# A change to a kernel

A Trainium2 kernel in raw Bass. Each change is traced through the code before it is run; then its result is given, and at the end why.

## The inputs

From the reference program:

~~~python
kernel_name = 'mk_gnn_resnorm_d1_gnn_r32_53ad30'
_drawn_inputs = setup_inputs
def setup_inputs(seed: int=0):
    np.random.seed(seed)
    _w = jnp.asarray
    def _rec_inputs():
        import jax
        import jax.numpy as jnp
        _gk = jax.random.key(seed)
        x = -0.0005121 + 1.001 * jax.random.normal(jax.random.fold_in(_gk, 1), (3125, 64), jnp.float32)
        _s = jax.random.randint(jax.random.fold_in(_gk, 2), (25000,), 0, 3125, jnp.int32)
        _d = jax.random.randint(jax.random.fold_in(_gk, 3), (25000,), 0, 3125, jnp.int32)
        _loop = jnp.arange(3125, dtype=jnp.int32)
        src = jnp.concatenate([_s, _d, _loop])
        dst = jnp.concatenate([_d, _s, _loop])
        _o = jnp.argsort(dst, stable=True)
        src = src[_o]
        dst = dst[_o]
        edge_weight1 = 0.000614103 + 0.999867 * jax.random.normal(jax.random.fold_in(_gk, 12), (53125, 1), jnp.float32)
        return (x, src, dst, edge_weight1)
    x, src, dst, edge_weight1 = _rec_inputs()
    def _L0_gnn_setup():
        import jax, jax.numpy as jnp
        import numpy as np
        N_NODES = 50000
        N_EDGES = 25000
        IN_C, HID_C, OUT_C = (64, 128, 64)
        def _mp_layer(x, src, dst, edge_attr, W, b):
            n = x.shape[0]
            loops = jnp.arange(n, dtype=src.dtype)
            src2 = jnp.concatenate([src, loops])
            dst2 = jnp.concatenate([dst, loops])
            ea2 = jnp.concatenate([edge_attr, jnp.zeros((n, edge_attr.shape[1]), dtype=edge_attr.dtype)], axis=0)
            x_i = x[dst2]
            x_j = x[src2]
            msg = jnp.concatenate([x_i, x_j, ea2], axis=1) @ W + b
            agg = jax.ops.segment_sum(msg, dst2, num_segments=n)
            return jax.nn.relu(agg)
        key = jax.random.key(seed)
        k = jax.random.split(key, 8)
        x = jax.random.normal(k[0], (N_NODES, IN_C), dtype=jnp.float32)
        edge_index = jax.random.randint(k[1], (2, N_EDGES), 0, N_NODES, dtype=jnp.int64)
        edge_attr = jax.random.normal(k[2], (N_EDGES, 1), dtype=jnp.float32)
        s1 = 1.0 / np.sqrt(2 * IN_C + 1)
        s2 = 1.0 / np.sqrt(2 * HID_C + 1)
        W1 = jax.random.uniform(k[3], (2 * IN_C + 1, HID_C), jnp.float32, -s1, s1)
        b1 = jax.random.uniform(k[4], (HID_C,), jnp.float32, -s1, s1)
        W2 = jax.random.uniform(k[5], (2 * HID_C + 1, OUT_C), jnp.float32, -s2, s2)
        b2 = jax.random.uniform(k[6], (OUT_C,), jnp.float32, -s2, s2)
        return {'x': x, 'edge_index': edge_index, 'edge_attr': edge_attr, 'W1': W1, 'b1': b1, 'W2': W2, 'b2': b2}
    _L0_gnn_all = _L0_gnn_setup()
    _L0_gnn_in = {k: v for k, v in _L0_gnn_all.items() if k in ('W1', 'b1', 'W2', 'b2')}
    del _L0_gnn_all
    return {'x': x, 'src': src, 'dst': dst, 'edge_weight1': edge_weight1, 'L0_gnn_W1': _L0_gnn_in['W1'], 'L0_gnn_b1': _L0_gnn_in['b1'], 'L0_gnn_W2': _L0_gnn_in['W2'], 'L0_gnn_b2': _L0_gnn_in['b2']}
def setup_inputs(seed=0):
    import zlib
    import numpy as np
    out = dict(_drawn_inputs(seed))
    spreads = {}
    factors = {}
    for name, (base, spread) in spreads.items():
        noise = np.random.default_rng([zlib.crc32(name.encode()), seed]).standard_normal(out[name].shape)
        drawn = base * np.exp(spread * noise) if base else spread * noise
        out[name] = jnp.asarray(drawn.astype(out[name].dtype))
    for name, factor in factors.items():
        out[name] = (out[name] * factor).astype(out[name].dtype)
    return out
~~~

## The kernel

This version passes the check below. Lines that stand in the diff are not repeated here, as marked.

~~~python
import concourse.bass as bass
from concourse import mybir
from contextlib import ExitStack
FP32 = mybir.dt.float32
BF16 = mybir.dt.bfloat16
I32 = mybir.dt.int32
ALU = mybir.AluOpType
ACT = mybir.ActivationFunctionType
AX = mybir.AxisListType
N = 3125
C = 64
HID = 128
# ... lines 13 to 23 stand in the diff
        def pb(name, shape, dt):
# ... lines 25 to 73 stand in the diff
        h_ready = sem("h_ready")
# ... lines 75 to 241 stand in the diff
    from concourse import mybir as _mybir
    from concourse.bass_utils import run_bass_kernel_spmd as _run
    nc = _bacc.Bacc("TRN2", target_bir_lowering=False, num_devices=1)
    E = src.shape[0]
# ... lines 246 to 253 stand in the diff
        args.append(nc.dram_tensor(f"in_{name}", a.shape, _mybir.dt.from_np(a.dtype), kind="ExternalInput").ap())
    out = nc.dram_tensor("out_0", [N, C], _mybir.dt.float32, kind="ExternalOutput").ap()
    gnn(nc, *args, out, E)
    r = _run(nc, [arrays], core_ids=[0])
    return r.results[0]["out_0"]
~~~

## The check

Each version is built for the chip and then run in the instruction-level simulator with its race detector on. The run must end, and the outputs must be finite and agree with the reference within bounds. A version can fail by a data race, a semaphore race, a deadlock, NaN or inf, wrong values, a read of memory that it has not written, or a refusal by the build. The simulator fills memory that was never written with NaN and refuses most reads of bytes that still belong to an earlier tile. The race detector takes semaphore waits and drains, with what follows from them, as order. Queue order serves between TensorE's matmuls and transposes, except in the row-tile case below; on another engine it does not order a compute instruction's write after an earlier compute instruction's read, whatever the distance. It also counts as data races, when nothing orders them, two engines on one PSUM bank and 32-partition quadrant, reads included; two matmuls from different row tiles of one tiling mode into one bank and quadrant; and two Pool instructions in which different Q7 cores both read or both write the same 16 partitions, the cores being counted from each operand's start partition. A wait on an engine's compute instruction covers its earlier compute instructions. Most reads of SBUF or PSUM bytes last written under another tensor's name are refused, padding included.

## Change 1, to the kernel above

~~~diff
--- before.py
+++ after.py
@@ -13,11 +13,21 @@
 Q = 125
 G = N // Q
 EPS = 1e-5
-def gnn(nc, x, edges, edge_attr, W1, b1, W2, b2, out, E):
+SLOTS = 128
+WD = 5
+K = N // WD
+KG = Q // WD
+J = K // Q
+LO = N // G
+PW = 3 * C
+SETS = ((0, 8, 0), (9, 8, 10), (17, 8, 18))
+SINGLE = 8
+KW = 26
+ROUND = 12582912.0
+BATCHES = ((0, 6), (6, 12), (12, 18), (18, 23), (23, 25))
+def gnn(nc, x, dst, edges, edge_attr, W1, b1, W2, b2, out, E):
     EC = E // Q
-    MW = C + 2
-    BANK_GROUPS = 512 // MW
-    NBANK = -(-G // BANK_GROUPS)
+    BG = max(b - a for a, b in BATCHES)
     with ExitStack() as ctx:
         def sb(name, shape, dt):
             return ctx.enter_context(nc.sbuf_tensor(name, shape, dt))
@@ -25,49 +35,120 @@
             return ctx.enter_context(nc.psum_tensor(name, shape, dt))
         def sem(name):
             return ctx.enter_context(nc.semaphore(name))
-        z_dram = nc.dram_tensor("z_scratch", [N, C], FP32, kind="Internal").ap()
+        z3_dram = nc.dram_tensor("z3_scratch", [N, PW], BF16, kind="Internal").ap()
+        se_dram = nc.dram_tensor("se_scratch", [N], FP32, kind="Internal").ap()
         w1c = sb("w1c", [128, HID], FP32)
         bw1 = sb("bw1", [2, HID], FP32)
         w2c = sb("w2c", [HID, 2 * C], FP32)
         bw2 = sb("bw2", [2, C], FP32)
         ident = sb("ident", [128, 128], FP32)
+        iota2 = sb("iota2", [128, SLOTS, 2], BF16)
+        thr = sb("thr", [Q, J], FP32)
+        ones = sb("ones", [Q, EC], BF16)
         x_nat = sb("x_nat", [Q, G, C], FP32)
         base = sb("base", [Q, G, C], FP32)
+        stats = sb("stats", [Q, G, 2], FP32)
+        adj = sb("adj", [128, G * G * Q + 1], BF16)
+        adj4 = adj[:, 0:G * G * Q].rearrange("p (g h e) -> p g h e", g=G, h=G)
+        free = [G * G * Q]
+        def tail(shape, dt):
+            n = 1
+            for s in shape[1:]:
+                n *= s
+            n *= 2 if dt in (FP32, I32) else 1
+            free[0] -= n + n % 2
+            ap = adj[0:shape[0], free[0] - free[0] % 2:free[0] - free[0] % 2 + n]
+            free[0] -= free[0] % 2
+            if dt is not BF16:
+                ap = ap.bitcast(dt)
+            if len(shape) == 3:
+                ap = ap.rearrange("p (a b) -> p a b", a=shape[1])
+            return ap
+        x_lo = tail([LO, G, C], FP32)
+        x_rest = tail([LO, G, C], FP32)
+        x_rest2 = tail([LO, G, C], FP32)
+        samp = tail([Q, 1], I32)
+        samp_b = tail([Q, Q], FP32)
+        junk = tail([Q, EC], BF16)
+        cnt1 = tail([Q, J], FP32)
+        cnt2 = tail([Q, J], FP32)
+        row_idx = tail([Q, J], I32)
+        off_idx = tail([Q, J], I32)
+        rows = tail([Q, J, EC], I32)
+        pairs = tail([Q, J, 2 * SLOTS], I32)
+        attrs = tail([Q, J, SLOTS], FP32)
+        lo_q = tail([Q, J, SLOTS], FP32)
+        lo_f = tail([Q, J, SLOTS], FP32)
+        hi_f = tail([Q, J, SLOTS], FP32)
+        d_f = tail([Q, J, SLOTS], FP32)
+        w_f = tail([Q, J, SLOTS], FP32)
+        p_f = tail([Q, J, SLOTS], FP32)
+        m_f = tail([Q, J, SLOTS], FP32)
+        key_f = tail([Q, J, SLOTS], FP32)
+        se_w = tail([Q, J, WD], FP32)
+        se_junk = tail([Q, J * WD, SLOTS], BF16)
+        assert free[0] >= 13 * G * Q
+        keyl = sb("keyl", [128, G, KW], BF16)
+        keyr = sb("keyr", [128, G, KW], BF16)
+        ohl = [sb(f"ohl{s}", [128, 5 if s == 0 else 4, SLOTS, 2], BF16) for s in range(3)]
+        ohr = [sb(f"ohr{s}", [128, 5 if s == 0 else 4, G * WD, 2], BF16) for s in range(3)]
+        parts = sb("parts", [LO, G * (PW + 1)], BF16)
+        x3 = parts[:, :].rearrange("p (h c) -> p h c", h=G)
+        z3 = parts[:, 0:G * PW].rearrange("p (h c) -> p h c", h=G)
+        s_sum = sb("s_sum", [Q, C], FP32)
         u = sb("u", [Q, 2 * C], FP32)
-        v = sb("v", [Q, 2], FP32)
         ut = sb("ut", [2 * C, Q], FP32)
         vt = sb("vt", [2, Q], FP32)
         ht = sb("ht", [HID, Q], FP32)
         zs = sb("zs", [Q, 3 * C], FP32)
+        zr = sb("zr", [Q, C], FP32)
+        zp = sb("zp", [Q, PW], BF16)
         t1 = sb("t1", [Q, C], FP32)
+        t2 = sb("t2", [Q, C], FP32)
+        f_o = sb("f_o", [Q, BG, C], FP32)
+        f_p = sb("f_p", [Q, BG, C], FP32)
+        f_e = sb("f_e", [Q, BG, C], FP32)
+        f_v = sb("f_v", [Q, 2, BG, C], FP32)
+        f_m = sb("f_m", [Q, BG], FP32)
+        f_s = sb("f_s", [Q, BG], FP32)
+        f_l = sb("f_l", [Q, BG], FP32)
+        f_bn = sb("f_bn", [Q, BG, 6], FP32)
+        f_mv = sb("f_mv", [Q, BG, 2], FP32)
+        f_r = sb("f_r", [Q, BG], FP32)
+        pset = [pb(f"pset{s}", [128, 2, 512], FP32) for s in range(3)]
+        acc = pb("acc", [128, 512], FP32)
         dense = pb("dense", [128, 512], FP32)
-        g_edges = sb("g_edges", [Q, EC, 2], I32)
-        g_attr = sb("g_attr", [Q, EC], FP32)
-        g_iota = sb("g_iota", [Q, N], FP32)
-        g_onehot = sb("g_onehot", [Q, N], FP32)
-        g_idx = sb("g_idx", [Q, 1], I32)
-        g_msg = sb("g_msg", [Q, MW], FP32)
-        g_dst = sb("g_dst", [Q, 1], FP32)
-        g_zero = sb("g_zero", [1, 512], FP32)
-        g_sum = sb("g_sum", [Q, G, MW], FP32)
-        g_acc = [pb(f"g_acc{b}", [128, 512], FP32) for b in range(NBANK)]
-        f_o = sb("f_o", [Q, G, C], FP32)
-        f_e = sb("f_e", [Q, G, C], FP32)
-        f_m = sb("f_m", [Q, G], FP32)
-        f_s = sb("f_s", [Q, G], FP32)
-        f_l = sb("f_l", [Q, G], FP32)
-        loaded = sem("loaded")
-        x_loaded = sem("x_loaded")
-        gl = sem("g_loaded")
+        def bank2(g):
+            return pset[(g // 2) % 3][:, g % 2, 0:PW]
+        samp_in = sem("samp_in")
+        xlo_in = sem("xlo_in")
+        w_in = sem("w_in")
+        xnat_in = sem("xnat_in")
+        rows_in = [sem(f"rows_in{j}") for j in range(J)]
+        pairs_in = [sem(f"pairs_in{j}") for j in range(J)]
+        attrs_in = [sem(f"attrs_in{j}") for j in range(J)]
+        se_out = sem("se_out")
+        se_in = sem("se_in")
+        z_out = sem("z_out")
+        z_in = sem("z_in")
+        o_out = [sem("o_out0"), sem("o_out1")]
         consts = sem("consts")
-        idx_ready = sem("idx_ready")
-        gathered = [sem(f"gathered{i}") for i in range(2)]
-        attr_ready = [sem(f"attr_ready{i}") for i in range(2)]
-        oh_ready = [sem(f"oh_ready{i}") for i in range(2)]
-        chunk_done = [sem(f"chunk_done{i}") for i in range(2)]
-        dve_chain = sem("dve_chain")
+        sampb_ready = sem("sampb_ready")
+        sampm_ready = sem("sampm_ready")
+        rowidx_ready = sem("rowidx_ready")
+        off_ready = sem("off_ready")
+        key_ready = sem("key_ready")
+        keyt_done = sem("keyt_done")
+        keys_ready = sem("keys_ready")
+        xs_act = sem("xs_act")
+        xs_dve = sem("xs_dve")
+        se_ready = sem("se_ready")
+        dch = sem("dve_chain")
+        oh_ready = [sem(f"oh_ready{s}") for s in range(3)]
+        built = [sem(f"built{s}") for s in range(4)]
+        evac = [sem(f"evac{s}") for s in range(4)]
         acc_done = sem("acc_done")
-        sum_ready = sem("sum_ready")
+        acc_read = sem("acc_read")
         u_ready = sem("u_ready")
         t_ready = sem("t_ready")
         ut_ready = sem("ut_ready")
@@ -75,167 +156,363 @@
         ht_ready = sem("ht_ready")
         zp_ready = sem("zp_ready")
         zs_ready = sem("zs_ready")
-        t1_ready = sem("t1_ready")
+        z3_ready = sem("z3_ready")
         base_ready = sem("base_ready")
-        z_stored = sem("z_stored")
-        fin = sem("fin")
-        fin_act = sem("fin_act")
-        out_stored = sem("out_stored")
+        pch = sem("pool_chain")
+        acc2_done = sem("acc2_done")
+        acc2_read = sem("acc2_read")
+        fch = sem("final_chain")
+        fact = sem("final_act")
+        o_ready = sem("o_ready")
         block = ctx.enter_context(nc.Block())
         @block.sync
         def _(sp):
-            sp.dma_start(w1c[0:C, :], W1[C:2 * C, :]).then_inc(loaded, 16)
-            sp.dma_start(w1c[C:2 * C, :], W1[0:C, :]).then_inc(loaded, 16)
-            sp.dma_start(bw1[0:1, :], b1.rearrange("(a n) -> a n", a=1)).then_inc(loaded, 16)
-            sp.dma_start(bw1[1:2, :], W1[2 * C:2 * C + 1, :]).then_inc(loaded, 16)
-            sp.dma_start(w2c[:, 0:C], W2[HID:2 * HID, :]).then_inc(loaded, 16)
-            sp.dma_start(w2c[:, C:2 * C], W2[0:HID, :]).then_inc(loaded, 16)
-            sp.dma_start(bw2[0:1, :], b2.rearrange("(a n) -> a n", a=1)).then_inc(loaded, 16)
-            sp.dma_start(bw2[1:2, :], W2[2 * HID:2 * HID + 1, :]).then_inc(loaded, 16)
-            sp.dma_start(x_nat[:, :, :], x.rearrange("(g q) c -> q g c", q=Q)).then_inc(x_loaded, 16)
-            sp.dma_start(g_edges[:, :, :], edges[0:E, :].rearrange("(p j) t -> p j t", p=Q)).then_inc(gl, 16)
-            sp.dma_start(g_attr[:, :], edge_attr[0:E].rearrange("(p j) -> p j", p=Q)).then_inc(gl, 16)
-            with sp.Fori(0, G) as g:
-                sp.wait_ge(zs_ready, g + 1)
-                sp.dma_start(z_dram[bass.ds(g * Q, Q), :], zs[:, 0:C]).then_inc(z_stored, 16)
-            sp.wait_ge(fin, 13)
-            sp.dma_start(out.rearrange("(g q) c -> q g c", q=Q), f_e[:, :, :]).then_inc(out_stored, 16)
-            sp.wait_ge(out_stored, 16)
+            sp.dma_start(samp, dst[:, 0:1]).then_inc(samp_in, 16)
+            sp.dma_start(x_lo, x.rearrange("(p h) c -> p h c", p=LO)).then_inc(xlo_in, 16)
+            sp.dma_start(w1c[0:C, :], W1[C:2 * C, :]).then_inc(w_in, 16)
+            sp.dma_start(w1c[C:2 * C, :], W1[0:C, :]).then_inc(w_in, 16)
+            sp.dma_start(bw1[0:1, :], b1.rearrange("(a n) -> a n", a=1)).then_inc(w_in, 16)
+            sp.dma_start(bw1[1:2, :], W1[2 * C:2 * C + 1, :]).then_inc(w_in, 16)
+            sp.dma_start(w2c[:, 0:C], W2[HID:2 * HID, :]).then_inc(w_in, 16)
+            sp.dma_start(w2c[:, C:2 * C], W2[0:HID, :]).then_inc(w_in, 16)
+            sp.dma_start(bw2[0:1, :], b2.rearrange("(a n) -> a n", a=1)).then_inc(w_in, 16)
+            sp.dma_start(bw2[1:2, :], W2[2 * HID:2 * HID + 1, :]).then_inc(w_in, 16)
+            sp.dma_start(x_nat[:, :, :], x.rearrange("(g q) c -> q g c", q=Q)).then_inc(xnat_in, 16)
+            sp.wait_ge(se_ready, J * WD)
+            with nc.allow_non_contiguous_dma(reason="one number per node"):
+                sp.dma_start(se_dram.rearrange("(j p r) -> p j r", p=Q, r=WD), se_w).then_inc(se_out, 16)
+                sp.wait_ge(se_out, 16)
+                sp.dma_start(stats[:, :, 1], se_dram.rearrange("(g q) -> q g", q=Q)).then_inc(se_in, 16)
+            for h in range(G):
+                sp.wait_ge(z3_ready, h + 1)
+                sp.dma_start(z3_dram[h * Q:(h + 1) * Q, :], zp[:, :]).then_inc(z_out, 16)
+            sp.wait_ge(z_out, 16 * G)
+            sp.wait_ge(acc_done, G)
+            sp.dma_start(z3, z3_dram.rearrange("(p h) c -> p h c", p=LO)).then_inc(z_in, 16)
+            for i, (a, b) in enumerate(BATCHES):
+                sp.wait_ge(o_ready, i + 1)
+                sp.dma_start(out[a * Q:b * Q, :].rearrange("(g q) c -> q g c", q=Q),
+                             f_v[:, i % 2, 0:b - a, :]).then_inc(o_out[i % 2], 16)
+            n = len(BATCHES)
+            sp.wait_ge(o_out[0], 16 * (n - n // 2))
+            sp.wait_ge(o_out[1], 16 * (n // 2))
         @block.gpsimd
         def _(gp):
             gp.memset(ident[:, :], 0.0).then_inc(consts, 1)
-            gp.memset(g_zero[:, :], 0.0).then_inc(consts, 1)
-            gp.memset(g_msg[:, C + 1:C + 2], 1.0).then_inc(consts, 1)
-            gp.iota(g_iota[:, :], [[1, N]], base=0, channel_multiplier=0,
+            gp.iota(thr[:, :], [[Q * WD, J]], base=0, channel_multiplier=WD,
                     allow_small_or_imprecise_dtypes=True).then_inc(consts, 1)
-            gp.wait_ge(consts, 4)
+            gp.wait_ge(consts, 2)
             gp.affine_select(out=ident[:, :], in_=ident[:, :], compare_op=ALU.not_equal, fill=1.0,
                              base=0, pattern=[[-1, 128]], channel_multiplier=1).then_inc(consts, 1)
-            gp.wait_ge(gl, 32)
-            for layer, table in ((0, x), (1, z_dram)):
-                if layer:
-                    gp.wait_ge(z_stored, 16 * G)
-                with gp.Fori(0, EC) as c:
-                    gp.wait_ge(chunk_done[layer], c)
-                    gp.tensor_copy(g_idx[:, :], g_edges[:, bass.ds(c, 1), 0]).then_inc(idx_ready, 1)
-                    gp.wait_ge(idx_ready, c + 1 + layer * EC)
-                    gp.tensor_copy(g_msg[:, C:C + 1], g_attr[:, bass.ds(c, 1)]).then_inc(attr_ready[layer], 1)
-                    gp.indirect_dma_start(g_msg[:, 0:C], None, table,
-                                          bass.IndirectOffsetOnAxis(g_idx[:, 0:1], 0)).then_inc(gathered[layer], 16)
-                if layer == 0:
-                    with gp.Fori(0, G) as g:
-                        gp.wait_ge(t1_ready, g + 1)
-                        gp.tensor_tensor(base[:, bass.ds(g, 1), :], t1[:, :].unsqueeze(1), zs[:, 2 * C:3 * C].unsqueeze(1), ALU.add)\
-                          .then_inc(base_ready, 1)
+            gp.memset(ones[:, :], 1.0).then_inc(consts, 1)
+            gp.iota(iota2[:, :, :], [[1, SLOTS], [0, 2]], base=0, channel_multiplier=0,
+                    allow_small_or_imprecise_dtypes=True).then_inc(consts, 1)
+            gp.memset(keyl[:, :, SINGLE + 1:SINGLE + 2], 0.0).then_inc(consts, 1)
+            gp.memset(keyr[:, :, SINGLE + 1:SINGLE + 2], 0.0).then_inc(consts, 1)
+            gp.memset(x3[:, :, PW:PW + 1], 1.0).then_inc(consts, 1)
+            gp.wait_ge(rowidx_ready, 1)
+            for j in range(J):
+                gp.indirect_dma_start(rows[:, j, :], None, dst,
+                                      bass.IndirectOffsetOnAxis(row_idx[:, j:j + 1], 0)).then_inc(rows_in[j], 16)
+            for j in range(J):
+                gp.wait_ge(off_ready, j + 1)
+                gp.indirect_dma_start(pairs[:, j, :], None, edges,
+                                      bass.IndirectOffsetOnAxis(off_idx[:, j:j + 1], 0)).then_inc(pairs_in[j], 16)
+            for j in range(J):
+                gp.indirect_dma_start(attrs[:, j, :], None, edge_attr,
+                                      bass.IndirectOffsetOnAxis(off_idx[:, j:j + 1], 0)).then_inc(attrs_in[j], 16)
+            gp.wait_ge(xnat_in, 16)
+            gp.wait_ge(se_in, 16)
+            n = 0
+            for h in range(G):
+                deg = stats[:, h, 0:1]
+                gp.wait_ge(acc_read, h + 1)
+                if h >= 1:
+                    gp.wait_ge(t_ready, h)
+                gp.tensor_tensor(u[:, 0:C], s_sum[:, :], x_nat[:, h, :], ALU.add)
+                gp.tensor_scalar(u[:, C:2 * C], x_nat[:, h, :], deg, None, ALU.mult).then_inc(u_ready, 1)
+                gp.wait_ge(zs_ready, h + 1)
+                if h >= 1:
+                    gp.wait_ge(z_out, 16 * h)
+                gp.tensor_copy(zp[:, 0:C], zs[:, 0:C]).then_inc(pch, 1)
+                gp.tensor_scalar(t1[:, :], zs[:, C:2 * C], deg, None, ALU.mult).then_inc(pch, 1)
+                gp.wait_ge(pch, n + 1)
+                gp.tensor_tensor(zr[:, :], zs[:, 0:C], zp[:, 0:C], ALU.subtract).then_inc(pch, 1)
+                gp.wait_ge(pch, n + 2)
+                gp.tensor_tensor(t2[:, :], t1[:, :], zs[:, 0:C], ALU.add).then_inc(pch, 1)
+                gp.wait_ge(pch, n + 3)
+                gp.tensor_copy(zp[:, C:2 * C], zr[:, :]).then_inc(pch, 1)
+                gp.wait_ge(pch, n + 4)
+                gp.tensor_tensor(base[:, h, :], t2[:, :], zs[:, 2 * C:3 * C], ALU.add).then_inc(base_ready, 1)
+                gp.wait_ge(pch, n + 5)
+                gp.tensor_tensor(zp[:, 2 * C:3 * C], zr[:, :], zp[:, C:2 * C], ALU.subtract).then_inc(z3_ready, 1)
+                n += 5
         @block.vector
         def _(dve):
             chain = [0]
             def link(ins):
                 chain[0] += 1
-                ins.then_inc(fin, 1)
-                dve.wait_ge(fin, chain[0])
-            dve.wait_ge(consts, 5)
-            dve.wait_ge(gl, 32)
-            for layer in range(2):
-                with dve.Fori(0, EC) as c:
-                    dve.wait_ge(chunk_done[layer], c)
-                    dve.tensor_copy(g_dst[:, :], g_edges[:, bass.ds(c, 1), 1]).then_inc(dve_chain, 1)
-                    dve.wait_ge(dve_chain, c + 1 + layer * EC)
-                    dve.tensor_scalar(g_onehot[:, :], g_iota[:, :], g_dst[:, 0:1], None, ALU.is_equal)\
-                       .then_inc(oh_ready[layer], 1)
-                dve.wait_ge(acc_done, layer + 1)
-                for b in range(NBANK):
-                    n = min(BANK_GROUPS, G - b * BANK_GROUPS)
-                    ins = dve.tensor_copy(g_sum[:, b * BANK_GROUPS:b * BANK_GROUPS + n, :],
-                                          g_acc[b][0:Q, 0:n * MW].rearrange("p (g m) -> p g m", m=MW))
-                ins.then_inc(sum_ready, 1)
-                dve.wait_ge(sum_ready, layer + 1)
-                if layer == 0:
-                    dve.wait_ge(x_loaded, 16)
-                    with dve.Fori(0, G) as g:
-                        dve.wait_ge(base_ready, g)
-                        dve.tensor_scalar(v[:, 0:1], g_sum[:, bass.ds(g, 1), C + 1], 1.0, None, ALU.add)\
-                           .then_inc(u_ready, 1)
-                        dve.tensor_copy(v[:, 1:2], g_sum[:, bass.ds(g, 1), C])
-                        dve.tensor_tensor(u[:, 0:C].unsqueeze(1), g_sum[:, bass.ds(g, 1), 0:C],
-                                          x_nat[:, bass.ds(g, 1), :], ALU.add)
-                        dve.wait_ge(u_ready, 2 * g + 1)
-                        dve.tensor_scalar(u[:, C:2 * C].unsqueeze(1), x_nat[:, bass.ds(g, 1), :], v[:, 0:1], None, ALU.mult)\
-                           .then_inc(u_ready, 1)
-                        dve.wait_ge(zs_ready, g + 1)
-                        dve.scalar_tensor_tensor(out=t1[:, :], in0=dense[0:Q, C:2 * C], scalar=v[:, 0:1],
-                                                 in1=zs[:, 0:C], op0=ALU.mult, op1=ALU.add).then_inc(t1_ready, 1)
-            dve.wait_ge(base_ready, G)
-            bc = lambda t: t[:, :].unsqueeze(2).broadcast_to([Q, G, C])
-            link(dve.tensor_tensor(f_o[:, :, :], g_sum[:, :, 0:C], base[:, :, :], ALU.add))
-            link(dve.tensor_scalar(f_o[:, :, :], f_o[:, :, :], 0.0, None, ALU.max))
-            link(dve.tensor_reduce(f_m[:, :], f_o[:, :, :], AX.X, ALU.max))
-            link(dve.tensor_tensor(f_o[:, :, :], f_o[:, :, :], bc(f_m), ALU.subtract))
-            dve.wait_ge(fin_act, 1)
-            link(dve.tensor_reduce(f_s[:, :], f_e[:, :, :], AX.X, ALU.add))
-            dve.wait_ge(fin_act, 2)
-            link(dve.tensor_tensor(f_o[:, :, :], f_o[:, :, :], bc(f_l), ALU.subtract))
-            link(dve.tensor_tensor(f_o[:, :, :], f_o[:, :, :], x_nat[:, :, :], ALU.add))
-            link(dve.tensor_reduce(f_m[:, :], f_o[:, :, :], AX.X, ALU.add))
-            link(dve.tensor_scalar(f_m[:, :], f_m[:, :], 1.0 / C, None, ALU.mult))
-            link(dve.tensor_tensor(f_o[:, :, :], f_o[:, :, :], bc(f_m), ALU.subtract))
-            dve.wait_ge(fin_act, 3)
-            link(dve.tensor_reduce(f_s[:, :], f_e[:, :, :], AX.X, ALU.add))
-            dve.wait_ge(fin_act, 4)
-            link(dve.reciprocal(f_m[:, :], f_l[:, :]))
-            link(dve.tensor_tensor(f_e[:, :, :], f_o[:, :, :], bc(f_m), ALU.mult))
+                ins.then_inc(dch, 1)
+                dve.wait_ge(dch, chain[0])
+            dve.wait_ge(samp_in, 16)
+            dve.tensor_copy(samp_b, samp.broadcast_to([Q, Q])).then_inc(sampb_ready, 1)
+            dve.wait_ge(sampm_ready, 1)
+            dve.wait_ge(consts, 4)
+            for j in range(J):
+                ins = dve.scalar_tensor_tensor(out=junk[:, 0:Q], in0=acc[0:Q, 0:Q], scalar=thr[:, j:j + 1],
+                                               in1=ones[:, 0:Q], op0=ALU.is_lt, op1=ALU.mult,
+                                               accum_out=cnt1[:, j:j + 1])
+                link(ins)
+            dve.tensor_scalar(row_idx, cnt1, -1.0, 0.0, ALU.add, ALU.max).then_inc(rowidx_ready, 1)
+            dve.wait_ge(xs_act, 1)
+            dve.tensor_tensor(x_rest, x_lo, x3[:, :, 0:C], ALU.subtract).then_inc(xs_dve, 1)
+            for j in range(J):
+                dve.wait_ge(rows_in[j], 16)
+                link(dve.scalar_tensor_tensor(out=junk[:, :], in0=rows[:, j, :], scalar=thr[:, j:j + 1],
+                                              in1=ones[:, :], op0=ALU.is_lt, op1=ALU.mult,
+                                              accum_out=cnt2[:, j:j + 1]))
+                dve.scalar_tensor_tensor(out=off_idx[:, j:j + 1], in0=row_idx[:, j:j + 1], scalar=float(EC),
+                                         in1=cnt2[:, j:j + 1], op0=ALU.mult, op1=ALU.add).then_inc(off_ready, 1)
+            dve.wait_ge(xs_act, 2)
+            dve.tensor_tensor(x3[:, :, 2 * C:PW], x_rest, x3[:, :, C:2 * C], ALU.subtract).then_inc(xs_dve, 1)
+            for j in range(J):
+                dve.wait_ge(pairs_in[j], 16)
+                pv = pairs[:, j, :].rearrange("p (s t) -> p s t", t=2)
+                srcs, dsts = pv[:, :, 0], pv[:, :, 1]
+                dve.tensor_scalar(d_f[:, j, :], dsts, thr[:, j:j + 1], None, ALU.subtract)
+                link(dve.tensor_scalar(lo_q[:, j, :], srcs, 1.0 / G, 0.5 / G - 0.5, ALU.mult, ALU.add))
+                link(dve.tensor_scalar(lo_f[:, j, :], lo_q[:, j, :], ROUND, ROUND, ALU.add, ALU.subtract))
+                dve.scalar_tensor_tensor(out=w_f[:, j, :], in0=d_f[:, j, :], scalar=-float(WD - 1), in1=d_f[:, j, :],
+                                         op0=ALU.add, op1=ALU.mult)
+                link(dve.scalar_tensor_tensor(out=hi_f[:, j, :], in0=lo_f[:, j, :], scalar=-float(G), in1=srcs,
+                                              op0=ALU.mult, op1=ALU.add))
+                dve.tensor_scalar(p_f[:, j, :], w_f[:, j, :], 0.0, 8192.0, ALU.is_gt, ALU.mult)
+                link(dve.scalar_tensor_tensor(out=m_f[:, j, :], in0=hi_f[:, j, :], scalar=float(WD), in1=d_f[:, j, :],
+                                              op0=ALU.mult, op1=ALU.add))
+                dve.tensor_tensor(key_f[:, j, :], m_f[:, j, :], p_f[:, j, :], ALU.add).then_inc(key_ready, 1)
+            def onehots(g, s):
+                w0, n, k0 = SETS[s]
+                n = (n + 1) // 2 + (s == 0)
+                if g >= 1:
+                    dve.wait_ge(built[s], g)
+                    if s == 0:
+                        dve.wait_ge(built[3], g)
+                for oh, key, width in ((ohl, keyl, SLOTS), (ohr, keyr, G * WD)):
+                    ins = dve.tensor_tensor(
+                        out=oh[s][:, :, :, :],
+                        in0=iota2[:, 0:width, :].unsqueeze(1).broadcast_to([128, n, width, 2]),
+                        in1=key[:, g, k0:k0 + 2 * n].rearrange("p (q o k) -> p q o k", o=1, k=2)
+                        .broadcast_to([128, n, width, 2]),
+                        op=ALU.is_equal)
+                ins.then_inc(oh_ready[s], 1)
+            for g in range(2):
+                if g == 0:
+                    dve.wait_ge(keys_ready, 1)
+                    dve.wait_ge(consts, 8)
+                for s in range(3):
+                    onehots(g, s)
+            for j in range(J):
+                dve.wait_ge(attrs_in[j], 16)
+                for r in range(WD):
+                    dve.scalar_tensor_tensor(out=se_junk[:, j * WD + r, :], in0=d_f[:, j, :], scalar=float(r),
+                                             in1=attrs[:, j, :], op0=ALU.is_equal, op1=ALU.mult,
+                                             accum_out=se_w[:, j, r:r + 1]).then_inc(se_ready, 1)
+            for h in range(G):
+                dve.wait_ge(acc_done, h + 1)
+                if h >= 1:
+                    dve.wait_ge(u_ready, h)
+                dve.tensor_reduce(s_sum[:, :], acc[0:Q, 0:PW].rearrange("p (t c) -> p c t", t=3), AX.X, ALU.add)
+                dve.tensor_scalar(stats[:, h, 0:1], acc[0:Q, PW:PW + 1], 1.0, None, ALU.add).then_inc(acc_read, 1)
+                if h + 2 < G:
+                    if (h + 2) % 5 == 0:
+                        dve.wait_ge(keys_ready, (h + 2) // 5 + 1)
+                    for s in range(3):
+                        onehots(h + 2, s)
+            fc = [0]
+            def flink(ins):
+                fc[0] += 1
+                ins.then_inc(fch, 1)
+                dve.wait_ge(fch, fc[0])
+            na = 0
+            for i, (a, b) in enumerate(BATCHES):
+                n = b - a
+                o, p, e, vv = f_o[:, 0:n, :], f_p[:, 0:n, :], f_e[:, 0:n, :], f_v[:, i % 2, 0:n, :]
+                def bc(t):
+                    return t[:, 0:n].unsqueeze(2).broadcast_to([Q, n, C])
+                for g in range(a, b):
+                    dve.wait_ge(acc2_done, g + 1)
+                    dve.tensor_reduce(f_o[:, g - a, :], bank2(g)[0:Q, :].rearrange("p (t c) -> p c t", t=3),
+                                      AX.X, ALU.add).then_inc(acc2_read, 1)
+                dve.wait_ge(acc2_read, b)
+                if i == 0:
+                    dve.wait_ge(base_ready, G)
+                flink(dve.tensor_tensor(p, o, base[:, a:b, :], ALU.add))
+                flink(dve.tensor_scalar(p, p, 0.0, None, ALU.max))
+                flink(dve.tensor_reduce(f_m[:, 0:n], p, AX.X, ALU.max))
+                flink(dve.tensor_tensor(o, p, bc(f_m), ALU.subtract))
+                dve.wait_ge(fact, na + 1)
+                flink(dve.tensor_reduce(f_s[:, 0:n], e, AX.X, ALU.add))
+                dve.tensor_tensor(p, o, x_nat[:, a:b, :], ALU.add)
+                dve.wait_ge(fact, na + 2)
+                if i >= 2:
+                    dve.wait_ge(o_out[i % 2], 16 * (i // 2))
+                flink(dve.tensor_tensor(o, p, bc(f_l), ALU.subtract))
+                for k in range(n):
+                    ins = dve.bn_stats(f_bn[:, k, :], o[:, k, :])
+                flink(ins)
+                for k in range(n):
+                    ins = dve.bn_aggr(f_mv[:, k, :], f_bn[:, k, :])
+                flink(ins)
+                dve.wait_ge(fact, na + 3)
+                flink(dve.reciprocal(f_r[:, 0:n], f_s[:, 0:n]))
+                for k in range(n):
+                    ins = dve.tensor_scalar(vv[:, k, :], o[:, k, :], f_mv[:, k, 0:1], f_r[:, k:k + 1],
+                                            ALU.subtract, ALU.mult)
+                flink(ins)
+                ins = None
+                na += 3
         @block.scalar
         def _(act):
-            with act.Fori(0, G) as g:
-                act.wait_ge(t_ready, g + 1)
-                act.activation(ut[:, :], dense[:, 0:Q], ACT.Copy)
-                act.activation(vt[:, :], dense[0:2, Q:2 * Q], ACT.Copy).then_inc(ut_ready, 1)
-                act.wait_ge(h_ready, g + 1)
-                act.activation(ht[:, :], dense[:, 256:256 + Q], ACT.Relu).then_inc(ht_ready, 1)
-                act.wait_ge(zp_ready, g + 1)
-                act.wait_ge(base_ready, g)
-                act.wait_ge(z_stored, 16 * g)
-                act.activation(zs[:, :], dense[0:Q, 0:3 * C], ACT.Copy).then_inc(zs_ready, 1)
-            act.wait_ge(fin, 4)
-            act.activation(f_e[:, :, :], f_o[:, :, :], ACT.Exp).then_inc(fin_act, 1)
-            act.wait_ge(fin, 5)
-            act.activation(f_l[:, :], f_s[:, :], ACT.Ln).then_inc(fin_act, 1)
-            act.wait_ge(fin, 10)
-            act.activation(f_e[:, :, :], f_o[:, :, :], ACT.Square).then_inc(fin_act, 1)
-            act.wait_ge(fin, 11)
-            act.activation(f_l[:, :], f_s[:, :], ACT.Sqrt, scale=1.0 / C, bias=EPS).then_inc(fin_act, 1)
+            act.wait_ge(xlo_in, 16)
+            act.activation(x3[:, :, 0:C], x_lo, ACT.Copy).then_inc(xs_act, 1)
+            act.wait_ge(xs_dve, 1)
+            act.activation(x3[:, :, C:2 * C], x_rest, ACT.Copy).then_inc(xs_act, 1)
+            for j in range(J):
+                bank = (acc, dense)[j % 2]
+                act.wait_ge(keyt_done, j + 1)
+                for t, key in enumerate((keyl, keyr)):
+                    src = bank[:, t * Q:(t + 1) * Q].rearrange("p (g k) -> p g k", g=5)
+                    act.activation(key[:, 5 * j:5 * j + 5, 0:9], src[:, :, 0:9], ACT.Copy)
+                    ins = act.activation(key[:, 5 * j:5 * j + 5, 10:26], src[:, :, 9:25], ACT.Copy)
+                ins.then_inc(keys_ready, 1)
+            def evacuate(g, s):
+                act.wait_ge(built[s], g + 1)
+                if s == 3:
+                    w0 = SINGLE * WD
+                    act.activation(adj4[:, g, :, w0:w0 + WD],
+                                   dense[:, 0:G * WD].rearrange("p (h e) -> p h e", h=G), ACT.Copy)\
+                       .then_inc(evac[3], 1)
+                else:
+                    w0 = SETS[s][0] * WD
+                    act.activation(adj4[:, g, :, w0:w0 + 8 * WD].rearrange("p h (b e) -> p b h e", b=2),
+                                   pset[s][:, :, 0:4 * WD * G].rearrange("p b (h e) -> p b h e", h=G), ACT.Copy)\
+                       .then_inc(evac[s], 1)
+            for g in range(-1, G + 1):
+                h = g - 1
+                b = g + 1 < G
+                if b:
+                    evacuate(g + 1, 3)
+                    evacuate(g + 1, 0)
+                if h >= 0:
+                    act.wait_ge(t_ready, h + 1)
+                    act.activation(ut[:, :], dense[:, 0:Q], ACT.Copy)
+                    act.activation(vt[:, :], dense[0:2, Q:2 * Q], ACT.Copy).then_inc(ut_ready, 1)
+                if b:
+                    evacuate(g + 1, 1)
+                if h >= 0:
+                    act.wait_ge(h_ready, h + 1)
+                    act.activation(ht[:, :], dense[:, 256:256 + Q], ACT.Relu).then_inc(ht_ready, 1)
+                if b:
+                    evacuate(g + 1, 2)
+                if h >= 0:
+                    act.wait_ge(zp_ready, h + 1)
+                    if h >= 1:
+                        act.wait_ge(z3_ready, h)
+                    act.activation(zs[:, :], dense[0:Q, 0:3 * C], ACT.Copy).then_inc(zs_ready, 1)
+            per = 0
+            for i, (a, b) in enumerate(BATCHES):
+                n = b - a
+                act.wait_ge(fch, per + 4)
+                act.activation(f_e[:, 0:n, :], f_o[:, 0:n, :], ACT.Exp).then_inc(fact, 1)
+                act.wait_ge(fch, per + 5)
+                act.activation(f_l[:, 0:n], f_s[:, 0:n], ACT.Ln).then_inc(fact, 1)
+                act.wait_ge(fch, per + 8)
+                act.activation(f_s[:, 0:n], f_mv[:, 0:n, 1], ACT.Sqrt, bias=EPS).then_inc(fact, 1)
+                per += 10
         @block.tensor
         def _(pe):
-            pe.wait_ge(consts, 5)
-            for layer in range(2):
-                if layer:
-                    pe.wait_ge(sum_ready, 1)
-                for b in range(NBANK):
-                    pe.matmul(g_acc[b][:, :], g_zero[:, 0:128], g_zero[:, :], start=True, stop=False)
-                with pe.Fori(0, EC) as c:
-                    pe.wait_ge(gathered[layer], 16 * (c + 1))
-                    pe.wait_ge(attr_ready[layer], c + 1)
-                    pe.wait_ge(oh_ready[layer], c + 1)
-                    for g in range(G):
-                        b, n = divmod(g, BANK_GROUPS)
-                        ins = pe.matmul(g_acc[b][0:Q, n * MW:(n + 1) * MW], g_onehot[:, g * Q:(g + 1) * Q],
-                                        g_msg[:, :], start=False, stop=False)
-                    ins.then_inc(chunk_done[layer], 1)
-                for b in range(NBANK):
-                    ins = pe.matmul(g_acc[b][:, :], g_zero[:, 0:128], g_zero[:, :], start=False, stop=True)
-                ins.then_inc(acc_done, 1)
-                if layer == 0:
-                    pe.wait_ge(loaded, 16 * 8)
-                    with pe.Fori(0, G) as g:
-                        pe.wait_ge(u_ready, 2 * g + 2)
-                        pe.transpose(dense[:, 0:Q], u[:, :], ident[0:Q, 0:Q])
-                        pe.transpose(dense[0:2, Q:2 * Q], v[:, :], ident[0:Q, 0:Q]).then_inc(t_ready, 1)
-                        pe.wait_ge(ut_ready, g + 1)
-                        pe.matmul(dense[:, 256:256 + Q], w1c[:, :], ut[:, :], start=True, stop=False)
-                        pe.matmul(dense[:, 256:256 + Q], bw1[:, :], vt[:, :], start=False, stop=True).then_inc(h_ready, 1)
-                        pe.wait_ge(ht_ready, g + 1)
-                        pe.matmul(dense[0:Q, 0:2 * C], ht[:, :], w2c[:, :], start=True, stop=True)
-                        pe.matmul(dense[0:Q, 2 * C:3 * C], vt[:, :], bw2[:, :], start=True, stop=True).then_inc(zp_ready, 1)
+            pe.wait_ge(consts, 3)
+            pe.wait_ge(sampb_ready, 1)
+            pe.matmul(acc[0:Q, 0:Q], samp_b, ident[0:Q, 0:Q], start=True, stop=True).then_inc(sampm_ready, 1)
+            pe.wait_ge(rowidx_ready, 1)
+            for j in range(J):
+                bank = (acc, dense)[j % 2]
+                pe.wait_ge(key_ready, j + 1)
+                if j >= 2:
+                    pe.wait_ge(keys_ready, j - 1)
+                pe.transpose(bank[:, 0:Q], lo_f[:, j, :], ident[0:Q, 0:Q])
+                pe.transpose(bank[:, Q:2 * Q], key_f[:, j, :], ident[0:Q, 0:Q]).then_inc(keyt_done, 1)
+            pe.wait_ge(keys_ready, J)
+            def build(g, s):
+                if g >= 1:
+                    pe.wait_ge(evac[s], g)
+                pe.wait_ge(oh_ready[s], g + 1)
+                for i in range(8):
+                    ins = pe.matmul(
+                        pset[s][:, i // 4, 0:4 * WD * G].rearrange("p (h e) -> p h e", h=G)[:, :, i % 4 * WD:(i % 4 + 1) * WD],
+                        ohl[s][:, i // 2, :, i % 2], ohr[s][:, i // 2, :, i % 2], start=True, stop=True)
+                ins.then_inc(built[s], 1)
+            def build_single(g):
+                pe.wait_ge(oh_ready[0], g + 1)
+                if g >= 3:
+                    pe.wait_ge(zs_ready, g - 2)
+                elif g >= 1:
+                    pe.wait_ge(evac[3], g)
+                pe.matmul(dense[:, 0:G * WD], ohl[0][:, 4, :, 0], ohr[0][:, 4, :, 0], start=True, stop=True)\
+                  .then_inc(built[3], 1)
+            def layer1(g, h0, h1):
+                if h0 == 0:
+                    pe.wait_ge(evac[2], g + 1)
+                    if g >= 1:
+                        pe.wait_ge(acc_read, g)
+                for h in range(h0, h1):
+                    ins = pe.matmul(acc[0:Q, 0:PW + 1], adj4[0:LO, g, h, :], x3[:, h, :],
+                                    start=(h == 0), stop=(h == G - 1))
+                if h1 == G:
+                    ins.then_inc(acc_done, 1)
+            for g in range(-1, G + 1):
+                h = g - 1
+                b, l, d = g + 1 < G, 0 <= g < G, h >= 0
+                if g == 0:
+                    pe.wait_ge(xs_dve, 2)
+                    pe.wait_ge(w_in, 16 * 8)
+                if b:
+                    build_single(g + 1)
+                    build(g + 1, 0)
+                if l:
+                    layer1(g, 0, 8)
+                if d:
+                    pe.wait_ge(u_ready, h + 1)
+                    if h + 2 < G:
+                        pe.wait_ge(evac[3], h + 3)
+                    else:
+                        pe.wait_ge(zs_ready, h)
+                    pe.transpose(dense[:, 0:Q], u[:, :], ident[0:Q, 0:Q])
+                    pe.transpose(dense[0:2, Q:2 * Q], stats[:, h, :], ident[0:Q, 0:Q]).then_inc(t_ready, 1)
+                if b:
+                    build(g + 1, 1)
+                if l:
+                    layer1(g, 8, 16)
+                if d:
+                    pe.wait_ge(ut_ready, h + 1)
+                    pe.matmul(dense[:, 256:256 + Q], w1c[:, :], ut[:, :], start=True, stop=False)
+                    pe.matmul(dense[:, 256:256 + Q], bw1[:, :], vt[:, :], start=False, stop=True).then_inc(h_ready, 1)
+                if b:
+                    build(g + 1, 2)
+                if l:
+                    layer1(g, 16, G)
+                if d:
+                    pe.wait_ge(ht_ready, h + 1)
+                    pe.matmul(dense[0:Q, 0:2 * C], ht[:, :], w2c[:, :], start=True, stop=True)
+                    pe.matmul(dense[0:Q, 2 * C:3 * C], vt[:, :], bw2[:, :], start=True, stop=True).then_inc(zp_ready, 1)
+            pe.wait_ge(z_in, 16)
+            for g in range(G):
+                if g >= 6:
+                    pe.wait_ge(acc2_read, g - 5)
+                for h in range(G):
+                    ins = pe.matmul(bank2(g)[0:Q, :], adj4[0:LO, g, h, :], z3[:, h, :],
+                                    start=(h == 0), stop=(h == G - 1))
+                ins.then_inc(acc2_done, 1)
 def kernel(x, src, dst, edge_weight1, L0_gnn_W1, L0_gnn_b1, L0_gnn_W2, L0_gnn_b2):
     import numpy as _np
     import concourse.bacc as _bacc
@@ -246,8 +523,9 @@
     arrays, args = {}, []
     edges = _np.stack([_np.asarray(src), _np.asarray(dst)], axis=1)
     edges = _np.concatenate([edges, _np.full((128, 2), N, edges.dtype)], axis=0)
-    attr = _np.concatenate([_np.asarray(edge_weight1)[:, 0], _np.zeros(128, _np.float32)])
-    for name, a in (("x", x), ("edges", edges), ("edge_attr", attr), ("W1", L0_gnn_W1), ("b1", L0_gnn_b1),
+    dst_rows = _np.asarray(dst).reshape(Q, -1)
+    attr = _np.concatenate([_np.asarray(edge_weight1)[:, 0], _np.zeros(128, _np.float32)])[:, None]
+    for name, a in (("x", x), ("dst", dst_rows), ("edges", edges), ("edge_attr", attr), ("W1", L0_gnn_W1), ("b1", L0_gnn_b1),
                     ("W2", L0_gnn_W2), ("b2", L0_gnn_b2)):
         a = _np.ascontiguousarray(a)
         arrays[f"in_{name}"] = a
~~~

### Trace

1. Hunks in order.
 - Constants: SLOTS, WD=5, K=625, J=5, LO=125, PW=192, SETS, BATCHES; `gnn` gains `dst`.
 - Buffers: `adj` with overlaid `tail` views, key and one-hot buffers, `parts` (`x3`, then `z3`), final buffers `f_*`; PSUM `pset` x3 (two banks each), `acc`, `dense`.
 - Semaphores: new set, among them `o_out[0..1]`, `fch`, `fact`, `o_ready`.
 - SP: loads, `se_w` through DRAM, `zp` stores, `z3` load, batched output stores.
 - Pool: constants, indirect gathers, layer-1 elementwise work.
 - DVE: offset search, keys, one-hots, sums, batched finish.
 - ACT: splits, key copies, adjacency evacuation, MLP copies, Exp/Ln/Sqrt.
 - PE: adjacency builds, layer1, MLP, layer 2.
 - Host: `dst_rows` [125,425]; `attr` becomes [E+128,1].

2. Space. PSUM: 3*2+1+1 = 8 banks, exactly full. SBUF per partition: `adj` is 78126*2 = 156252 B. Weights, `ident` and `iota2` take 2816; `thr`+`ones` 870; `x_nat`+`base` 12800; `stats` 200; keys 2600; `ohl` 6656; `ohr` 6500; `parts` 9650; `s_sum` through `t2` 4188; the `f_*` group 7968. The sum is 210500 B against about 208 KiB, so about 2,300 B remain before padding. The Trainium skill's SBUF page gives about 208 KiB usable, so this closes.

3. Does `tail` fit? Elements: x views 9600, `samp` and `samp_b` 252, `junk` 426, four [Q,J] views 40, `rows` 4250, `pairs` 2560, nine slot arrays 11520, `se_w` 50, `se_junk` 3200: 31898. From 78124 this leaves 46226, above 13*3125 = 40625. Starts are even, so fp32 bitcasts are aligned.

4. Is the overlay overwritten while live? `adj4[:, 14]` covers 43750..46875 and is the first to touch it. ACT evacuates 14 at g=13, after earlier `t_ready` waits. `t_ready` follows `u_ready`, which follows `gp.wait_ge(se_in, 16)`, hence `se_out` and `se_ready` at 25. The last DVE use of the overlay precedes that count; this chain orders it.

5. Index arithmetic. `thr[p,j]` = 625j+5p. `samp_b.T @ ident` puts samp[n] in every row of `acc`, so `cnt1-1` is the row and `row*425+cnt2` the offset. Padding gives d=5 in the last group, w=5>0, key at least 8192: masked. `keyl` columns 0..8 and 10..25 hold k=0..24, and column 9 is zeroed. Sets start at 0, 10 and 18. A mean group has 85 edges against 128 slots. Values hold.

6. Layer-1 pipeline, trips g=-1, 1, 24. At g=-1 only builds of 0 occur, and ACT evacuates them. At g=1, `build_single(2)` waits `evac[3]` 2, from ACT's previous trip; `layer1(1)` waits `evac[2]` 2; the transposes wait `u_ready` 1 and `evac[3]` 3, which ACT supplies first in its trip. At g=24, b is false; h=23 takes `zs_ready` 23, supplied by ACT's trip 23. No cycle among these engines.

7. Can `z_out` counts mix? Pool waits `z_out` at 16*h before rewriting `zp`, so one store is in flight. `z3` replaces `x3` after `acc_done` 25. Both are views of `parts`, under one name. Layer 2 waits `z_in`; banks recycle with `acc2_read` g-5. At g=6 that needs 1: the bank's former user is g=0. Closed.

8. Final `fch` numbering per batch: add 1, max 2, reduce 3, subtract 4, sum 5, normalised input 6, stats 7, aggregate 8, reciprocal 9, output scaling 10. ACT waits per+4, per+5, per+8 and adds 10. `fact` gives three per batch, matching `na += 3`.

9. A local ordering question: `dve.tensor_tensor(p, o, x_nat...)` has no increment, and the next instruction, after `dve.wait_ge(fact, na + 2)`, reads `p` and writes `o`. The Ln behind that count waits only on `fch` per+5, before the `p` write. No printed wait covers that `p` write or `o` read. The Trainium skill's VectorE page says the DRAIN that follows every DVE op does not make a same-engine read-after-write safe. This stands as a hazard.

10. Output handshake. SP runs `sp.wait_ge(o_ready, i + 1)` for i=0..4. Who increments `o_ready`? DVE ends a batch with `flink(ins)`, whose body increments only `fch`, then `ins = None` and `na += 3`. ACT increments `fact` in this phase, PE `acc2_done`, Pool is finished. Searching every engine, the name occurs only at `o_ready = sem("o_ready")` and in SP's wait. The omitted lines, the unchanged `h_ready` declaration among them, are outside the engine bodies.

11. Following it through: `o_ready` stays 0, so SP blocks at i=0 and issues no output DMA. DVE computes batches 0 and 1; at i=2 it waits `o_out[0]` >= 16, which only SP's first output store could raise. ACT then waits for `fch` 28, batch 2's aggregate, which never comes. PE needs `acc2_read` from later batches: batch 2 already reads 12..17, so count 18 lets PE run up to g=23 and stop at g=24, needing 19.

12. Weighing. The missing increment stops the run on every schedule and no other line can release SP. The step 9 pair is a second hazard that a detector reporting at once could name earlier, in batch 0. The certain stall ranks first, so the forecast is a run that never ends, with a data race as the main alternative.

Verdict before the run: it deadlocks (chance of passing: 3 in 100).

### Result

The version was refused by the build.

~~~text
ValueError: Your last dimension for in_dst ap.ap=[[425, 125]] isn't contiguous! This results in O(n) DMAs for 1 element each. Fix or silence with `dma_start(..., allow_slow_non_contiguous=True)` or `with nc.allow_non_contiguous_dma(reason=...)`, which add [1, 1] padding
  line 534, in kernel: gnn(nc, *args, out, E)
  line 168, in gnn: @block.sync
  line 170, in _: sp.dma_start(samp, dst[:, 0:1]).then_inc(samp_in, 16)
~~~

## Trying a fix

The build refuses `sp.dma_start(samp, dst[:, 0:1])`, a line the change added. Its source takes one int32 from each of 125 rows of `dst_rows`, whose pitch is 53125/125 = 425, hence `[[425, 125]]`. The column is wanted, so the repair can permit this one DMA; the `se_w` round trip, also element-wise, already has its permission. Two faults the refusal hid are mended too. As steps 10 and 11 hold, nothing raises `o_ready`; a batch ends with its tenth `flink`, so SP can wait on `fch` at 10*(i+1), leaving ACT's numbering alone. Step 9's `p` write needs a wait before `p` is read and `o` rewritten; placed before the `f_s` reduction, it is covered by that `flink`, with counts unchanged.

~~~diff
--- before.py
+++ after.py
@@ -168,5 +168,6 @@
         @block.sync
         def _(sp):
-            sp.dma_start(samp, dst[:, 0:1]).then_inc(samp_in, 16)
+            with nc.allow_non_contiguous_dma(reason="first edge of each row"):
+                sp.dma_start(samp, dst[:, 0:1]).then_inc(samp_in, 16)
             sp.dma_start(x_lo, x.rearrange("(p h) c -> p h c", p=LO)).then_inc(xlo_in, 16)
             sp.dma_start(w1c[0:C, :], W1[C:2 * C, :]).then_inc(w_in, 16)
@@ -191,5 +192,5 @@
             sp.dma_start(z3, z3_dram.rearrange("(p h) c -> p h c", p=LO)).then_inc(z_in, 16)
             for i, (a, b) in enumerate(BATCHES):
-                sp.wait_ge(o_ready, i + 1)
+                sp.wait_ge(fch, 10 * (i + 1))
                 sp.dma_start(out[a * Q:b * Q, :].rearrange("(g q) c -> q g c", q=Q),
                              f_v[:, i % 2, 0:b - a, :]).then_inc(o_out[i % 2], 16)
@@ -352,6 +353,6 @@
                 flink(dve.tensor_tensor(o, p, bc(f_m), ALU.subtract))
                 dve.wait_ge(fact, na + 1)
+                dve.tensor_tensor(p, o, x_nat[:, a:b, :], ALU.add)
                 flink(dve.tensor_reduce(f_s[:, 0:n], e, AX.X, ALU.add))
-                dve.tensor_tensor(p, o, x_nat[:, a:b, :], ALU.add)
                 dve.wait_ge(fact, na + 2)
                 if i >= 2:
~~~

The permission admits the strided column. `fch` reaches 10 per batch only after the scaling into `f_v`, and later increments follow the counted ones, so SP's waits are ordered and release `o_out`. The moved addition reads `o` after count 4 and is covered by count 5. No space is added. The remaining risk is a further build refusal or race in the gathers or the overlay, which have not yet run; a pass is somewhat more likely than not. Chance of passing: 68 in 100.

The patched version passed the check.

The pass confirms the three hunks together: the build accepts the column, the run ends and the check reports no race. None was tested alone, and the patched version was not run on a chip. The permission hunk lets the build accept the transfer; it does not make the column contiguous, and the DMA still moves one element per run. Adding `x_nat` before the `f_s` sum places that addition ahead of the count that Ln waits for. "also element-wise" is true only of the load into `stats`; the `se_w` store moves runs of 5 numbers.

## Why change 1 failed

The rule comes from the builder's message: in raw Bass, a DMA pattern whose last remaining dimension on the DRAM side is not contiguous needs explicit permission. The Trainium skill's DMA page gives the cost behind it: a strided last dimension lowers to one descriptor per element. Before the change, the printed SP loads had contiguous last dimensions, such as the 64 channels of `x`, so none needed it. The permission accepts the element-wise form, and the 125 wanted elements stay the same.

On a chip. The build refuses this version, so no program exists and nothing reaches a chip.

The trace in hindsight. No step visited the pattern of `sp.dma_start(samp, dst[:, 0:1])`. Step 1 passed over it as "loads", step 5 used its values, and legality of the DMA was assumed. The printed `with nc.allow_non_contiguous_dma(reason="one number per node"):` shows that such permission exists, and the row length 425 shows the stride.

Steps 10 and 11 are right from the code, but that stall needs a program, and the failing version was never built. The patched version lets SP wait on `fch` at `10 * (i + 1)` instead. Step 9's `p` write is ordered there too, since the `flink` of the `f_s` sum now covers it. No run showed either fault by itself. The ranking in step 12 weighed only run-time faults, so its forecast of a run that never ends was false, as was the verdict of a deadlock: there was no run.

Step 2's sum recounts. The one-hots are 13 slots in all: `ohl` 6656 and `ohr` 6500 agree, and the `f_*` group comes to 7968 B with batches of six. The total stays below about 208 KiB.

To carry over. When a change adds a DMA, work out the step of the last dimension left in its patterns once dimensions of size one are dropped. Where it is not contiguous on the DRAM side, as for one column of a row-major tensor there, either make it contiguous or check that the call stands inside `nc.allow_non_contiguous_dma` or passes `allow_slow_non_contiguous=True`, before tracing any semaphore.
